# A change to a kernel

A Trainium2 kernel in Tile. Each change is traced through the code before it is run; then its result is given, and at the end why.

## The inputs

The reference program's inputs, by name, type and shape:

~~~text
x: float32 [4096, 512]
adj: int32 [4096, 4096]
L0_gnn_W: float32 [8, 512, 64]
L0_gnn_a: float32 [8, 128, 1]
L1_gnn_W1: float32 [8, 512, 64]
L1_gnn_a1: float32 [8, 128]
L1_gnn_Wo: float32 [512, 512]
L1_gnn_ao: float32 [1024]
L1_gnn_lin1_w: float32 [512, 1024]
L1_gnn_lin1_b: float32 [1024]
L1_gnn_lin2_w: float32 [1024, 512]
L1_gnn_lin2_b: float32 [512]
~~~

## The kernel

This version passes the check below. Parts that the changes do not touch are left out, as marked.

~~~python
import math
from contextlib import ExitStack
import concourse.bass as bass
import concourse.tile as tile
from concourse import mybir
from concourse.bass import ts
from concourse.masks import make_identity
from concourse._compat import with_exitstack
F32 = mybir.dt.float32
BF16 = mybir.dt.bfloat16
I32 = mybir.dt.int32
U8 = mybir.dt.uint8
# ... lines 13 to 16 left out
PSUM = bass.MemoryType.PSUM
DRAM = bass.MemoryType.DRAM
P = 128
N = 4096
F = 512
NT = N // P
NB = 512
NBLK = N // NB
NJ = NB // P
FC = F // P
G = 2
MG = 8
HID = 1024
HC = HID // P
HF = F // 2
ALPHA = 0.2
EPS = 1e-5
BIAS = -127.0
HS = 8
# ... lines 36 to 46 stand in the diff
def tail(lam, k):
    p = math.exp(-lam)
    for i in range(k):
        p *= lam / (i + 1)
    total = 0.0
    for i in range(k, k + 60):
        total += p
        p *= lam / (i + 1)
    return total
class Part:
    def __init__(self, t, lo, hi, last):
        self.t, self.lo, self.hi, self.last = t, lo, hi, last
        top = t * P
        r = 3 if t == 0 else 1
        self.segs = []
        j = lo
        while j < hi:
            lim = min(hi, (j // 1024 + 1) * 1024)
            lam, k = 0.0, j
            while k < lim:
                more = lam + rate(top, k)
                if k - j >= 8 * r and tail(more, 8 * r) > 3e-7:
                    break
                lam, k = more, k + 1
            if 0 < lim - k < 8:
                k = lim - 8
            self.segs.append((j, k - j, r))
            j = k
        lam = sum(rate(top, j) for j in range(lo, hi))
        k = 8
        while tail(lam, k) > 2e-6:
            k += 8
        self.k = k
        lams = [
            sum(rate(n, j) for n in range(top + h * HN, top + (h + 1) * HN) for j in range(lo, hi))
            for h in range(2)
        ]
        room = lambda lam: math.ceil((lam + 4.2 * math.sqrt(lam)) / P)
        self.n = room(sum(lams))
# ... lines 86 to 92 stand in the diff
        size = min(max(1, round(self.n / steps / 2)), GC // 2)
        for _ in range(steps - 1):
            assert a + size <= self.off and b - size >= self.chunks[0]
            out.append(([(a, size), (b - size, size)], list(range(size)), list(range(size, 2 * size))))
            a, b = a + size, b - size
        assert b - a <= GC
        out.append((
            [(a, b - a)],
            list(range(min(self.chunks[0], b) - a)),
            list(range(max(self.off, a) - a, b - a)),
        ))
        return out
# ... lines 105 to 111 stand in the diff
        self.aug = heads > 1
        self.width = dim + 1 if self.aug else dim
@with_exitstack
def dense_path(
    ctx: ExitStack,
    tc: tile.TileContext,
    x: bass.AP,
    adj: bass.AP,
    adj_t: bass.AP,
# ... lines 121 to 131 left out
):
# ... lines 133 to 135 left out
    st2 = Stage("l2", 1, 512, dest_first=True)
    const = ctx.enter_context(tc.tile_pool(name="const", bufs=1))
    dram = ctx.enter_context(tc.tile_pool(name="dram", bufs=1, space=DRAM))
    ident = const.tile([P, P], F32, name="ident")
    make_identity(nc, ident)
    ones = const.tile([P, P], F32, name="ones")
    nc.gpsimd.memset(ones, 1.0)
    eps = const.tile([P, 1], F32, name="eps")
    nc.gpsimd.memset(eps, EPS)
    mask_d = dram.tile([N, N], U8, name="mask_d")
    mask_t_d = dram.tile([NBLK, P, NT, NB], I8, name="mask_t_d")
    x1_d = dram.tile([N, F], F32, name="x1_d")
    for st in (st0, st1, st2):
        hs = st.heads
        st.h_d = dram.tile([N, hs * st.width], F32, name=f"h_{st.name}")
        st.d_row = dram.tile([hs * NT, P], F32, name=f"drow_{st.name}")
        st.u_row = dram.tile([hs * NT, P], F32, name=f"urow_{st.name}")
        st.v_row = dram.tile([hs * NT, P], F32, name=f"vrow_{st.name}")
        st.s = const.tile([P, hs, NT], F32, name=f"s_{st.name}")
        st.d = const.tile([P, hs, NT], F32, name=f"d_{st.name}")
        st.d2 = const.tile([P, hs, NT], F32, name=f"d2_{st.name}")
    def row_of(rows, h, lo, n):
        flat = rows.rearrange("a b -> (a b)")
        return flat[h * N + lo : h * N + lo + n].partition_broadcast(P)
    def load_projection(pool, st, w, a):
# ... lines 161 to 165 left out
        with tc.tile_pool(name=f"wload_{st.name}", bufs=2) as wp:
            for side in range(2):
                ab = wp.tile([P, hs, dm], F32, name="ab")
                nc.sync.dma_start(ab, a[:, ts(side, dm)].partition_broadcast(P))
                at = side if st.dest_first else 1 - side
                for c in range(FC):
                    prod = wp.tile([P, hs, dm], F32, name="prod")
                    nc.vector.tensor_mul(prod, w_sb[:, c], ab)
                    nc.vector.tensor_reduce(wa[:, c, at, :], prod, AX.X, OP.add)
# ... lines 175 to 183 left out
        ph = ps.tile([P, hs, dm], F32, name="ph")
# ... lines 185 to 196 left out
    def to_rows(sb, ps, cols, rows, hs):
        flat = cols.rearrange("p h t -> p (h t)")
        total = hs * NT
        for lo in range(0, total, P):
            n = min(P, total - lo)
            pr = ps.tile([P, P], F32, name="pr")
            nc.tensor.transpose(pr[:n, :], flat[:, lo : lo + n], ident)
            rsb = sb.tile([P, P], F32, name="rsb")
            nc.vector.tensor_copy(rsb[:n, :], pr[:n, :])
            nc.sync.dma_start(rows[lo : lo + n, :], rsb[:n, :])
    def row_shifts(st, first):
        hs = st.heads
        with tc.tile_pool(name=f"mx_{st.name}", bufs=1) as big, tc.tile_pool(
            name=f"mx2_{st.name}", bufs=2
        ) as sb, tc.tile_pool(name=f"mxp_{st.name}", bufs=2, space=PSUM) as ps:
# ... lines 212 to 214 left out
            for h in range(hs):
                t = big.tile([P, N], F32, name=f"db{h}")
                nc.sync.dma_start(t, row_of(st.d_row, h, 0, N))
# ... lines 218 to 220 left out
                db.append(t)
                dmin.append(lo)
            mx = big.tile([P, hs, NT], F32, name="mx")
            for t in range(NT):
                mk = sb.tile([P, N], U8, name="mk")
                if first:
                    raw = sb.tile([P, N], I32, name="raw")
# ... lines 228 to 232 left out
                for h in range(hs):
                    junk = big.tile([P, N], BF16, name="junk")
# ... lines 235 to 241 left out
            for h in range(hs):
                nc.vector.scalar_tensor_tensor(
                    z[:, h], mx[:, h], dmin[h], st.s[:, h], op0=OP.add, op1=OP.add
# ... lines 245 to 259 left out
    def column_sums(pool, ps, st, hsb):
# ... lines 261 to 263 left out
        for lo in range(0, w, step):
            pc = ps.tile([P, step], F32, name="pc")
            for c in range(NT):
                nc.tensor.matmul(
                    pc, ones, hsb[:, c, lo : lo + step], start=(c == 0), stop=(c == NT - 1)
# ... lines 269 to 271 left out
    def load_mask(pool, stage, b, first):
        tiles = []
        for g in range(NT // MG):
            mk = pool.tile([P, MG, NB], I8, name="mkt", bufs=6 if first else 5)
            if first:
# ... lines 277 to 292 left out
            tiles.append(mk)
        return tiles
    def weights(sb, st, masks, h, b):
# ... lines 296 to 299 left out
        for c in range(0, NT, G):
            lg = sb.tile([P, G, NB], F32, name="lg")
            for i in range(G):
                low = sb.tile([P, NB], F32, name="low")
                nc.scalar.activation(low, vb, AF.Identity, bias=st.d2[:, h, c + i : c + i + 1])
                nc.vector.scalar_tensor_tensor(
                    lg[:, i, :], ub, st.d[:, h, c + i : c + i + 1], low, op0=OP.add, op1=OP.max
                )
            mk = masks[c // MG][:, c % MG : c % MG + G, :]
            nc.vector.scalar_tensor_tensor(lg, lg, 0.0, mk, op0=OP.min, op1=OP.add)
            pw = sb.tile([P, G, NB], F32, name="pw")
            nc.scalar.activation(pw, lg, AF.Exp)
            yield c, pw
    def elu(sb, t):
        ex = sb.tile([P, F], F32, name="ex")
        nc.vector.tensor_scalar_min(ex, t, 0.0)
        nc.scalar.activation(ex, ex, AF.Exp)
        nc.vector.scalar_tensor_tensor(t, ex, -1.0, t, op0=OP.add, op1=OP.max)
    def layernorm(sb, tiles, dst):
        mv = sb.tile([P, NJ, 2], F32, name="mv")
        for j in range(NJ):
# ... lines 321 to 323 left out
        sd = sb.tile([P, NJ], F32, name="sd")
        nc.scalar.activation(sd, mv[:, :, 1], AF.Sqrt, bias=eps)
        nc.vector.reciprocal(sd, sd)
        for j in range(NJ):
# ... lines 328 to 330 left out
    def heads_attention(st, first, nxt, proj_of, finish):
        hs, dm, w = st.heads, st.dim, st.width
        with ExitStack() as pools:
            big = pools.enter_context(tc.tile_pool(name=f"big_{st.name}", bufs=1))
            proj = load_projection(big, nxt, *proj_of)
            sb = pools.enter_context(tc.tile_pool(name=f"sb_{st.name}", bufs=2))
            wk = pools.enter_context(tc.tile_pool(name=f"wk_{st.name}", bufs=3))
            pacc = pools.enter_context(tc.tile_pool(name=f"acc_{st.name}", bufs=2, space=PSUM))
            ps = pools.enter_context(tc.tile_pool(name=f"ps_{st.name}", bufs=1, space=PSUM))
            hsb = load_h(big, st)
            cs = column_sums(big, ps, st, hsb).rearrange("p (h w) -> p h w", h=hs)
            for b in range(NBLK):
                masks = load_mask(sb, sb, b, first)
                num = big.tile([P, NJ, hs, w], F32, name="num")
                for h in range(hs):
                    acc = pacc.tile([w, NB], F32, name="acc")
                    for c, pw in weights(wk, st, masks, h, b):
# ... lines 348 to 357 left out
                    po = pacc.tile([P, NJ, P], F32, name="po")
                    for j in range(NJ):
                        nc.tensor.transpose(po[:, j, :w], ot[:, ts(j, P)], ident[:w, :w])
                    nc.scalar.copy(num[:, :, h, :], po[:, :, :w])
                o = big.tile([P, NJ, F], F32, name="o")
                for j in range(NJ):
# ... lines 364 to 367 left out
                    nc.gpsimd.tensor_mul(fix, cs, none[:, :, None].to_broadcast([P, hs, w]))
# ... lines 369 to 371 left out
                    nc.gpsimd.tensor_mul(
                        o[:, j, :].rearrange("p (h o) -> p h o", h=hs),
                        nj[:, :, :dm],
                        rd[:, :, None].to_broadcast([P, hs, dm]),
                    )
                finish(sb, o, b)
                for j in range(NJ):
                    project(sb, ps, nxt, proj, o[:, j, :], b * NJ + j)
    def finish0(sb, o, b):
        for j in range(NJ):
            xr = sb.tile([P, F], F32, name="xr")
            nc.sync.dma_start(xr, x[ts(b * NJ + j, P), :])
            nc.gpsimd.tensor_add(o[:, j, :], o[:, j, :], xr)
        tiles = [o[:, j, :] for j in range(NJ)]
        layernorm(sb, tiles, tiles)
        for j in range(NJ):
            nc.sync.dma_start(x1_d[ts(b * NJ + j, P), :], tiles[j])
    def finish1(sb, o, b):
        for j in range(NJ):
            elu(sb, o[:, j, :])
    with tc.tile_pool(name="pre1", bufs=1) as big, tc.tile_pool(name="pre", bufs=3) as sb, \
            tc.tile_pool(name="prep", bufs=2, space=PSUM) as ps:
        proj = load_projection(big, st0, w0, a0)
        for t in range(NT):
            xr = sb.tile([P, F], F32, name="xr")
            nc.sync.dma_start(xr, x[ts(t, P), :])
            project(sb, ps, st0, proj, xr, t)
    row_shifts(st0, first=True)
    heads_attention(st0, True, st1, (w1, a1), finish0)
    row_shifts(st1, first=False)
    heads_attention(st1, False, st2, (wo, ao), finish1)
    st = st2
    row_shifts(st, first=False)
    with tc.tile_pool(name="big_l2", bufs=1) as big, tc.tile_pool(name="sb_l2", bufs=2) as sb, \
            tc.tile_pool(name="wk_l2", bufs=2) as wk, \
            tc.tile_pool(name="acc_l2", bufs=1, space=PSUM) as pacc, \
            tc.tile_pool(name="ps_l2", bufs=1, space=PSUM) as ps:
# ... lines 409 to 430 left out
        for b in range(NBLK):
# ... lines 432 to 451 left out
            nc.vector.scalar_tensor_tensor(rd, none, float(N), den, op0=OP.mult, op1=OP.add)
            nc.vector.reciprocal(rd, rd)
            ht = big.tile([P, FC, NB], F32, tag="ht", name="ht")
            for c in range(FC):
                g = ht[:, c, :]
                nc.vector.scalar_tensor_tensor(
                    g, none, cs[:, c : c + 1], acc[c], op0=OP.mult, op1=OP.add
# ... lines 459 to 469 left out
            y = big.tile([P, NJ, F], F32, tag="ht", name="y")
            for j in range(NJ):
                xr = sb.tile([P, F], F32, name="xr")
                nc.sync.dma_start(xr, x1_d[ts(b * NJ + j, P), :])
                nc.gpsimd.tensor_add(xr, xr, l2b)
                p2 = ps.tile([P, F], F32, name="pc")
# ... lines 476 to 480 left out
            tiles = [y[:, j, :] for j in range(NJ)]
            layernorm(sb, tiles, tiles)
            for j in range(NJ):
                nc.sync.dma_start(out[ts(b * NJ + j, P), :], tiles[j])
@with_exitstack
def sparse_path(
    ctx: ExitStack,
# ... lines 488 to 502 left out
):
    nc = tc.nc
    pts = parts()
    for n, p in enumerate(pts):
        p.first = sum(q.n for q in pts[:n])
        p.at = sum(q.blocks for q in pts[:n])
    total = sum(p.n for p in pts)
    blocks_ = sum(p.blocks for p in pts)
    most = max(p.blocks for p in pts)
# ... lines 512 to 514 left out
    const = ctx.enter_context(tc.tile_pool(name="sconst", bufs=1))
    dram = ctx.enter_context(tc.tile_pool(name="sdram", bufs=1, space=DRAM))
# ... lines 517 to 521 left out
    ones = const.tile([P, 1], F32, name="s_ones")
    nc.gpsimd.memset(ones, 1.0)
    share = const.tile([P, 1], F32, name="s_share")
    nc.gpsimd.memset(share, 1.0 / N)
# ... lines 526 to 538 left out
    class Stage2:
        def __init__(self, name, heads, dim, dest_first):
            self.name, self.heads, self.dim, self.dest_first = name, heads, dim, dest_first
            self.row = F + heads if heads > 1 else F + 2
            self.part = HF + heads // 2
            self.wide = HF + heads
            self.table = dram.tile([N + 1, self.row], F32, name=f"table_{name}")
            self.s = const.tile([P, NT, heads], F32, name=f"ss_{name}")
            self.s3 = const.tile([P, NT, 2, 3, heads], BF16, name=f"s3_{name}")
            self.xparts = const.tile([P, FC, NT], F32, name=f"xparts_{name}")
    st0 = Stage2("t0", 8, 64, dest_first=False)
    st1 = Stage2("t1", 8, 64, dest_first=True)
    st2 = Stage2("t2", 1, 512, dest_first=True)
    x1_d = dram.tile([N, F], F32, name="sx1_d")
    def load_projection(pool, st, w, a):
        hs, dm = st.heads, st.dim
        st.w = pool.tile([P, FC, 2, st.wide], F32, name=f"sw_{st.name}")
        for c in range(FC):
            for j in range(2):
                mine = st.w[:, c, j, :HF]
                if hs > 1:
                    nc.sync.dma_start(
                        mine.rearrange("p (k o) -> p k o", o=dm),
                        w[ts(j, hs // 2), ts(c, P), :].rearrange("k f o -> f k o"),
                    )
                else:
                    nc.sync.dma_start(mine, w[0, ts(c, P), ts(j, HF)])
        with tc.tile_pool(name=f"swload_{st.name}", bufs=2) as wp:
            for side in range(2):
                ab = wp.tile([P, hs, dm], F32, name="sab")
                nc.sync.dma_start(ab, a[:, ts(side, dm)].partition_broadcast(P))
                d = (side == 1) == st.dest_first
                for c in range(FC):
# ... lines 572 to 575 left out
                    if hs > 1:
                        at = HF if d else HF + hs // 2
                        nc.vector.tensor_reduce(
                            st.w[:, c, :, at : at + hs // 2],
                            prod.rearrange("p j (h d) -> p j h d", d=dm), AX.X, OP.add,
                        )
                    else:
                        nc.vector.tensor_reduce(st.w[:, c, int(d), HF:], prod, AX.XY, OP.add)
    def turn_in(sb, ps, st, src, t):
# ... lines 585 to 588 left out
        for c in range(FC):
            nc.scalar.activation(
                xt[:, c, :], pt[:, c, :], AF.Copy, accum_out=st.xparts[:, c, t : t + 1]
            )
        return xt
    def project_in(ps, st, columns, n=P):
        halves = []
        for j in range(2):
            ph = ps.tile([P, st.wide], F32, name="ph")
            for c in range(FC):
                nc.tensor.matmul(ph[:n], columns(c), st.w[:, c, j], start=(c == 0), stop=(c == FC - 1))
            halves.append(ph)
        return halves
    def project_out(sb, st, halves, t, n=P):
        hs = st.heads
        hrow = sb.tile([P, F + HS], F32, name="hrow")[:n, : st.row]
        if hs == 1:
            nc.scalar.copy(hrow[:, 0:1], ones[:n])
        for j, ph in enumerate(halves):
# ... lines 608 to 610 left out
        nc.sync.dma_start(st.table[t * P : t * P + n, :], hrow)
        st.hrow = hrow
# ... lines 613 to 617 left out
    def split_s(sb, st, lo, n):
        shape = [P, n, 2, st.heads]
        s2 = sb.tile([P, 8, 2, HS], F32, name="s2")[:, :n, :, : st.heads]
        nc.vector.tensor_tensor(
            s2,
            st.s[:, lo : lo + n, None, :].to_broadcast(shape),
            half[:, None, :, None].to_broadcast(shape),
            op=OP.mult,
        )
        part = st.s3[:, lo : lo + n]
        nc.vector.tensor_copy(part[:, :, :, 0, :], s2)
        nc.vector.tensor_sub(s2, s2, part[:, :, :, 0, :])
        nc.vector.tensor_copy(part[:, :, :, 1, :], s2)
        nc.vector.tensor_sub(part[:, :, :, 2, :], s2, part[:, :, :, 1, :])
    def project_mean(sb, ps, st):
        mean = sb.tile([P, FC], F32, name="mean")
        nc.vector.tensor_reduce(mean, st.xparts, AX.X, OP.add)
        nc.vector.tensor_scalar_mul(mean, mean, 1.0 / N)
        project_out(sb, st, project_in(ps, st, lambda c: mean[:, c : c + 1], 1), NT, 1)
    def mean_of_all_but(pool, ps, st, t):
        rest = pool.tile([P, 2, FC], F32, name="rest_mean")
        for i, (lo, hi) in enumerate(((0, t), (t + 1, NT))):
            if lo < hi:
                nc.vector.tensor_reduce(rest[:, i], st.xparts[:, :, lo:hi], AX.X, OP.add)
            else:
                nc.vector.memset(rest[:, i], 0.0)
        nc.vector.tensor_add(rest[:, 0], rest[:, 0], rest[:, 1])
        nc.vector.tensor_scalar_mul(rest[:, 0], rest[:, 0], 1.0 / N)
        halves = project_in(ps, st, lambda c: rest[:, 0, c : c + 1], 1)
        mrow = pool.tile([1, F + HS], F32, name="mrow")[:, : st.row]
        if st.heads == 1:
            nc.scalar.copy(mrow[:, 0:1], ones[:1])
        for j, ph in enumerate(halves):
            part = HF + st.heads // 2 if st.heads > 1 else HF + j
            at = j * st.part if st.heads > 1 else 1 + j * HF
            nc.scalar.copy(mrow[:, at : at + part], ph[:1, :part])
        return mrow
    def finish_mean(ps, st, mrow):
        lo = 0 if st.heads > 1 else 1
        mid = st.row // 2
        for a, b in ((lo, mid), (mid, st.row)):
            pm = ps.tile([P, st.wide], F32, name="ph")
            nc.tensor.matmul(pm[:1, : b - a], share, st.hrow[:, a:b], start=True, stop=True)
            nc.vector.tensor_add(mrow[:, a:b], mrow[:, a:b], pm[:1, : b - a])
        nc.sync.dma_start(st.table[N : N + 1, :], mrow)
    def edge_constants(big):
# ... lines 664 to 668 left out
        places = big.tile([P, N // KW, P], BF16, name="places")
# ... lines 670 to 672 left out
        for w in range(1, N // KW):
            nc.gpsimd.memset(places[64:65, w], w * KW / 8192)
        iota_e = big.tile([P, most * P], F32, name="iota_e")
        nc.gpsimd.iota(iota_e, [[1, most * P]], base=0, channel_multiplier=0, allow_small_or_imprecise_dtypes=True)
# ... lines 677 to 687 left out
        before = big.tile([P, P], F32, name="before")
# ... lines 689 to 693 left out
        after = big.tile([P, P], F32, name="after")
# ... lines 695 to 700 left out
        for i, value in enumerate((-8192.0, 2.0**-14 - 1.0)):
            tile_ = big.tile([P, 1], F32, name=f"value{i}")
            nc.gpsimd.memset(tile_, value)
            values.append(tile_)
        def by_parts(name, of, rows=slice(0, P), rest=None):
            out_ = big.tile([P, len(pts)], F32, name=name)
            if rest is not None:
                nc.gpsimd.memset(out_, rest)
            v = 0
            while v < len(pts):
                e = v
                while e < len(pts) and of(pts[e]) == of(pts[v]):
                    e += 1
                nc.gpsimd.memset(out_[rows, v:e], float(of(pts[v])))
                v = e
            return out_
        others = slice(HN, P)
        mids = by_parts("mids", lambda p: 0.5 - p.chunks[1] * P, others, 0.5)
        ends_at = by_parts("ends_at", lambda p: -p.n * P, others, 0.0)
        return frac, places, iota_e, iota_k, row1, own_b, before, values, mids, ends_at, by_parts
    def signs_of(sb, t, pieces=1):
        raw = sb.tile([P, N], I32, name="raw", bufs=2)
        sg = sb.tile([P, N], BF16, name="sg")
        w = N // pieces
# ... lines 725 to 728 left out
        return sg
    def find_edges(big, sb, ps, pk, constants, sg, beside):
        frac, places, iota_e, iota_k, row1, own_b, before, (less, under), mids, ends_at, by_parts = constants
        nv = len(pts)
        over = big.tile([P, 4, nv], F32, name="over")
        degs = big.tile([P, nv], F32, name="degs")
        counts = big.tile([P, nv], F32, name="counts")
        starts = big.tile([P, nv], F32, name="starts")
        ends = big.tile([P, nv], F32, name="ends")
# ... lines 738 to 744 stand in the diff
            at = 0
            for w0_ in range(p.lo // 1024 * 1024, p.hi, 1024):
                a, b = max(w0_, p.lo), min(w0_ + 1024, p.hi)
                key = pk.tile([P, 1024], F32, name="key")
                for j in [a] + list(range((a // KW + 1) * KW, b, KW)):
                    e, w = min(b, (j // KW + 1) * KW), j // KW
                    out_ = key[:, j - w0_ : e - w0_]
                    nc.tensor.matmul(out_, ident_b, sg[:, j:e], start=True, stop=False)
                    nc.tensor.matmul(out_, places[:, w], frac[:, j - w * KW : e - w * KW], start=False, stop=True)
                for j, n, r in p.segs:
                    if not a <= j < b:
                        continue
                    part = key[:, j - w0_ : j - w0_ + n]
# ... lines 758 to 767 left out
            skip = sum(n <= r8 for _, n, _ in p.segs)
            last = cand.rearrange("p (s e) -> p s e", e=r8)[:, skip:, r8 - 1]
            nc.vector.tensor_reduce(over[:, 0, v : v + 1], last, AX.X, OP.max)
# ... lines 771 to 778 left out
            nc.scalar.activation(qs[:, :k], lst, AF.Identity, bias=less, scale=8192.0)
# ... lines 780 to 783 left out
            nc.gpsimd.tensor_scalar(deg, balance, 0.5, k / 2, op0=OP.mult, op1=OP.add)
# ... lines 785 to 788 left out
            elif not p.last:
                nc.gpsimd.tensor_copy(degsum, deg)
            if p.last:
# ... lines 792 to 794 left out
                nc.gpsimd.tensor_scalar(mean[:, 2:3], sum_, 0.5, float(N), op0=OP.is_lt, op1=OP.mult)
# ... lines 796 to 801 left out
            prs = ps.tile([P, 1], F32, name="prs", tag="small")
            nc.tensor.matmul(prs, before, deg, start=True, stop=True)
            nc.scalar.activation(qs[:, k:], prs, AF.Identity, bias=ends_at[:, v : v + 1], scale=-1.0)
            lim = sb.tile([P, 1], F32, name="lim")
            nc.gpsimd.tensor_sub(lim, deg, mids[:, v : v + 1])
            first = starts[:, v : v + 1]
            nc.scalar.activation(first, prs, AF.Identity, bias=mids[:, v : v + 1], scale=-1.0)
            nc.scalar.activation(ends[:, v : v + 1], prs, AF.Identity, bias=lim)
            wide = p.blocks * P
            here = s1[:, p.at * P : p.at * P + wide]
            sides = sb.tile([P, 2, most * P], BF16, name="sides")[:, :, :wide]
            nc.scalar.activation(sides[:, 0], iota_e[:, :wide], AF.Sign, bias=first)
            nc.scalar.activation(sides[:, 1], iota_e[:, :wide], AF.Sign, bias=ends[:, v : v + 1], scale=-1.0)
# ... lines 815 to 818 left out
            shape = [P, 2, k + 1]
            for h in range(2):
                nc.scalar.activation(rhs[:, h, : k + 1], qs, AF.Copy, scale=half[:, h : h + 1])
            nc.gpsimd.tensor_mul(q2, qs[:, None, :].to_broadcast(shape), half[:, :, None].to_broadcast(shape))
# ... lines 823 to 825 left out
            for lo in range(0, nch, per):
                m = min(per, nch - lo)
                pl = ps.tile([P, m, k + 2], F32, name="pl")
                nc.tensor.matmul(
                    pl, ident_b, own_b[:, None, kmax - k :].to_broadcast([P, m, k + 2]), start=True, stop=False
                )
                last = None
                for block, groups, chunks in blocks_in(p, lo, m):
                    for of, w in ((rhs, k + 2), (rest, k + 1)):
                        if last:
                            nc.tensor.matmul(*last, start=False, stop=False)
                        last = pl[:, chunks, :w], s1[:, ts(p.at + block, P)], of[:, groups, :w]
                nc.tensor.matmul(*last, start=False, stop=True)
                cs = slice(c0 + lo, c0 + lo + m)
# ... lines 840 to 843 left out
                if k < 100:
                    shape = [P, m, k]
                    nc.vector.tensor_tensor(
                        sel, iota_k[:, lo : lo + m, :k], pl[:, :, k : k + 1].to_broadcast(shape), op=OP.is_equal
                    )
                    nc.vector.tensor_tensor(sel, sel, pl[:, :, :k], op=OP.mult)
                    nc.vector.tensor_reduce(src, sel, AX.X, OP.add)
# ... lines 851 to 859 left out
                nc.gpsimd.tensor_scalar(past, nl[:, cs], -0.5, 2.0 * N, op0=OP.is_lt, op1=OP.mult)
                nc.gpsimd.tensor_add(past, past, src)
                nc.gpsimd.tensor_copy(idx[:, cs], past)
            if p.last:
                beside(t)
        nc.vector.tensor_tensor(over[:, 1], degs, by_parts("room_k", lambda p: p.k - 0.5), op=OP.is_gt)
        groups = by_parts("room_n", lambda p: p.chunks[0] * P)
        nc.gpsimd.memset(groups[HN:], 2.0 * N * longest)
# ... lines 868 to 872 left out
        pt = ps.tile([P, nv], F32, name="pt_n", tag="small")
        nc.tensor.matmul(pt[:1], ones, counts, start=True, stop=True)
        full = big.tile([1, nv], F32, name="full")
        nc.vector.tensor_tensor(full, pt[:1], by_parts("room", lambda p: p.n * P)[:1], op=OP.is_gt)
        nc.gpsimd.memset(worst[:, 1:2], 0.0)
        nc.vector.tensor_reduce(worst[:1, 1:2], full, AX.X, OP.max)
        nc.vector.tensor_add(worst[:, 0:1], worst[:, 0:1], worst[:, 1:2])
        pf = ps.tile([P, 1], F32, name="prs", tag="small")
        nc.tensor.matmul(pf[:1], worst[:, 0:1], ones, start=True, stop=True)
        nc.vector.tensor_copy(flag, pf[:1])
    def blocks_in(p, lo, m):
# ... lines 884 to 898 stand in the diff
        def pick(self, a, base=0):
            at = 0
            for first, n in self.runs:
                yield slice(at, at + n), a[:, first - base : first - base + n]
                at += n
    def units_of(order):
# ... lines 905 to 916 stand in the diff
    class Attention:
        def __init__(self, st, gp, wk, pacc, ps):
# ... lines 919 to 932 stand in the diff
            st, hs = self.st, self.st.heads
            base, n = parts_of(t)[0].first, sum(p.n for p in parts_of(t))
            wide = n > WIDE
            for name, of in (("s", self.s), ("ls", self.ls)):
                of[t] = self.wk.tile(
                    [P, widest if wide else WIDE, hs], F32, name=f"{name}{hs}",
                    tag=f"{name}w" if wide else name, bufs=1 if wide else 3,
                )[:, :n]
            def scores(p, lo):
                pss = self.ps.tile([P, 20, 3, hs], F32, name="pss")
                m = min(20, p.n - lo)
                nc.tensor.matmul(
                    pss[:, :m], ident_b,
                    hole[:, p.first + lo : p.first + lo + m, :, None].to_broadcast([P, m, 3, hs]),
                    start=True, stop=False,
                )
                todo = blocks_in(p, lo, m)
                for block, groups, chunks in todo:
                    nc.tensor.matmul(
                        pss[:, chunks].rearrange("p m a h -> p m (a h)"),
                        s1[:, ts(p.at + block, P)],
                        st.s3[:, t, groups].rearrange("p g a h -> p g (a h)"),
                        start=False, stop=(block, groups, chunks) == todo[-1],
                    )
                return p.first - base + lo, pss[:, :m]
            def collect(lo, pss):
                nc.vector.tensor_reduce(
                    self.s[t][:, lo : lo + pss.shape[1]], pss.rearrange("p m a h -> p m h a"), AX.X, OP.add
# ... lines 961 to 964 left out
            last = scores(*cuts[-1])
            def rest():
                collect(*last)
                flat = self.s[t].rearrange("p m h -> p (m h)")
                nc.vector.scalar_tensor_tensor(
                    self.ls[t].rearrange("p m h -> p (m h)"), flat, ALPHA, flat, op0=OP.mult, op1=OP.max
                )
            return rest
        def weights(self, u):
            hs, base = self.st.heads, parts_of(u.t)[0].first
            z = self.wk.tile([P, GC, hs], F32, name="z")[:, : u.n]
# ... lines 976 to 978 left out
            else:
                d, by = u.g[:, : u.n, F + 1 : self.st.row], lambda a: a
# ... lines 981 to 986 left out
            if hs > 1:
                nc.scalar.activation(d, zd, AF.Exp)
                u.wp = self.ps.tile([P, GC, hs], F32, name="wp")
                nc.scalar.activation(u.wp[:, : u.n], z, AF.Exp)
            else:
                u.w = self.wk.tile([P, GC, hs], F32, name="w")
                nc.scalar.activation(u.w[:, : u.n], z, AF.Exp)
        def add(self, u):
            hs, n = self.st.heads, u.n
            if u.first:
                self.acc[u.t] = self.pacc.tile([P, 2, F], F32, name="acc")
                left = [sum(p.chunks[h] for p in pts if p.t == u.t) for h in range(2)]
                self.seen[u.t] = [0, 0], left
            sm = self.wk.tile([P, most_slots, HN], F32, name="sm")
            node = {k: nl[:, c : c + 1] for k, c in enumerate(u.chunks)}
            seen, left = self.seen[u.t]
            todo, at = [], 0
            for g, slots in enumerate(u.slots):
                of_g = iota_n[:, g * HN : (g + 1) * HN]
                if hs > 1:
                    k, n_ = slots[0], len(slots)
                    c = u.chunks[k]
                    assert u.chunks[k : k + n_] == list(range(c, c + n_))
                    shape = [P, n_, HN]
                    nc.vector.tensor_tensor(
                        sm[:, at : at + n_],
                        of_g[:, None, :].to_broadcast(shape),
                        nl[:, c : c + n_, None].to_broadcast(shape),
                        op=OP.is_equal,
                    )
                for i, k in enumerate(slots):
# ... lines 1018 to 1022 left out
                    todo.append((i, g, k, at + i, seen[g] == 1, seen[g] == left[g]))
                at += len(slots)
            todo.sort(key=lambda x: x[:2])
            acc, part = self.acc[u.t], self.st.part
            if hs > 1:
# ... lines 1028 to 1030 left out
                nc.vector.tensor_mul(body, body, wp[:, :, :, None].to_broadcast(body.shape))
                ways = [(acc[:, j, :part], lambda k, j=j: halves[:, 2 * k + j]) for j in range(2)]
            else:
                ways = [
                    (acc[:, 0, : HF + 1], lambda k: u.g[:, k, : HF + 1]),
                    (acc[:, 1, 1 : HF + 1], lambda k: u.g[:, k, HF + 1 : F + 1]),
                ]
            for m in sorted({x[0] for x in todo}):
                for out_, rows in ways:
                    for i, g, k, slot, start, stop in todo:
                        if i == m:
                            nc.tensor.matmul(
                                out_[g * HN : (g + 1) * HN], sm[:, slot], rows(k), start=start, stop=stop
# ... lines 1044 to 1054 left out
        def normal(self, sb, t):
            o = sb.tile([P, F], F32, name="o")
            acc, rd = self.acc.pop(t), self.den.pop(t)
            if self.st.heads > 1:
                shape = [P, 2, HS // 2, DM]
                nc.vector.tensor_tensor(
                    o.rearrange("p (j h w) -> p j h w", j=2, w=DM),
                    acc[:, :, :HF].rearrange("p j (h w) -> p j h w", w=DM),
                    rd.rearrange("p (j h) -> p j h", j=2)[:, :, :, None].to_broadcast(shape),
# ... lines 1064 to 1070 left out
    def elu(sb, o):
        ex = sb.tile([P, F], F32, name="ex")
        nc.scalar.activation(ex, o, AF.Relu, scale=-1.0)
        nc.scalar.activation(ex, ex, AF.Exp, scale=-1.0)
        return lambda: nc.vector.scalar_tensor_tensor(o, ex, -1.0, o, op0=OP.add, op1=OP.max)
    def layernorm(sb, y):
# ... lines 1077 to 1079 left out
        nc.vector.bn_aggr(mv, bs)
        rs = sb.tile([P, 2], F32, name="rstd")
        lg, r = rs[:, 0:1], rs[:, 1:2]
        nc.scalar.activation(lg, mv[:, 1:2], AF.Ln, bias=eps)
        nc.scalar.activation(r, lg, AF.Exp, scale=-0.5)
        def rest():
            nc.vector.scalar_tensor_tensor(lg, mv[:, 1:2], EPS, r, op0=OP.add, op1=OP.mult)
            nc.vector.scalar_tensor_tensor(lg, lg, -0.5, r, op0=OP.mult, op1=OP.mult)
            nc.vector.scalar_tensor_tensor(r, lg, 1.5, r, op0=OP.add, op1=OP.mult)
# ... lines 1089 to 1095 stand in the diff
                tc.tile_pool(name=f"hq_{st.name}", bufs=2, space=PSUM, reuse_waits="tile") as ps, \
                tc.manual_schedule():
# ... lines 1098 to 1108 stand in the diff
            at.weights(units[0])
            def divide(t):
                at.inverse(sb, t)
                o = at.normal(sb, t)
                return norm, t, o, finish(o, t, extra.pop(t))
            def norm(t, o, rest):
                rest()
                xt = turn_in(pp, ps, nxt, o, t)
                return project, t, xt
            def project(t, xt):
# ... lines 1119 to 1127 stand in the diff
                        ways.remove(way)
# ... lines 1129 to 1135 stand in the diff
                if u.first and pos + 2 < NT:
                    spread = at.spread(order[pos + 2])
                    extra[order[pos + 2]] = fetch(order[pos + 2])
                run(project)
                if i + 1 < len(units):
                    at.weights(units[i + 1])
# ... lines 1142 to 1153 stand in the diff
                    spread()
            ways.append((divide, order[-1]))
            while ways:
                for of in (project, split, rows, norm, divide):
                    run(of)
            finish_mean(ps, nxt, mrow)
    layers = ctx.enter_context(ExitStack())
    late = layers.enter_context(tc.tile_pool(name="late", bufs=1, side="right"))
    with ExitStack() as pools:
        big = pools.enter_context(tc.tile_pool(name="eb", bufs=1))
        sb = pools.enter_context(tc.tile_pool(name="es", bufs=2))
        sg0 = signs_of(sb, 0, 8)
        constants = edge_constants(big)
        load_projection(big, st0, w0, a0)
        ps = pools.enter_context(tc.tile_pool(name="ep", bufs=1, space=PSUM))
        pp = pools.enter_context(tc.tile_pool(name="eq", bufs=2, space=PSUM))
        pk = pools.enter_context(tc.tile_pool(name="ek", bufs=2, space=PSUM))
        def beside(t):
            xr = sb.tile([P, F], F32, name="xr")
            nc.sync.dma_start(xr, x[ts(t, P), :])
            xt = turn_in(sb, pp, st0, xr, t)
            project_out(sb, st0, project_in(pp, st0, lambda c: xt[:, c, :]), t)
            if t % 8 == 7:
                split_s(sb, st0, t - 7, 8)
            if t == 8:
                load_projection(late, st1, w1, a1)
            if t == 16:
# ... lines 1181 to 1190 stand in the diff
        return xr
    def finish0(o, t, xr):
        nc.vector.tensor_add(o, o, xr)
        norm = layernorm(sb, o)
        def rest():
            norm()
            nc.sync.dma_start(x1_d[ts(t, P), :], o)
        return rest
# ... lines 1199 to 1221 stand in the diff
        nc.sync.dma_start(l2w, lin2_w.rearrange("(c p) o -> p c o", p=P))
        l1b_r = big.tile([HC, P], F32, name="sl1b_r")
        nc.sync.dma_start(l1b_r, lin1_b.rearrange("(c p) -> c p", p=P))
        l2b = big.tile([P, F], F32, name="sl2b")
        nc.sync.dma_start(l2b, lin2_b.partition_broadcast(P))
        hts, hids, ready, open_ = {}, {}, [], []
        def fold(t):
            o = at.normal(sb, t)
            elu(sb, o)()
            return o
        def turn(t, o):
            b = next(b for b, block in enumerate(blocks) if t in block)
            j, nb = blocks[b].index(t), len(blocks[b])
            if j == 0:
                while any(r[1] == b - 2 and r[0] is first_dense for r in ready):
# ... lines 1237 to 1246 left out
        def piece():
            close()
            of, *what = ready.pop(0)
            of(*what)
        def close():
            while open_:
                open_.pop(0)()
        def first_dense(b, ks):
            if 0 in ks:
                hids[b] = big.tile([P, HC, NB], F32, name="shid")
            for k in ks:
                n = len(blocks[b]) * P
# ... lines 1259 to 1264 left out
        def second_dense(b, j):
            t = blocks[b][j]
            xr = sb.tile([P, F], F32, name="xr", bufs=3)
            nc.sync.dma_start(xr, x1_d[ts(t, P), :])
            nc.vector.tensor_add(xr, xr, l2b)
            p2 = ps.tile([P, F], F32, name="p2", tag="p", bufs=2)
# ... lines 1271 to 1278 left out
            open_.append(rest)
        for t in order[:2]:
            at.spread(t)()
        at.weights(units[0])
# ... lines 1283 to 1286 left out
        pace = {t: 0.0 for t in blocks[0]}
        for last, block in zip(blocks, blocks[1:]):
            chunks = sum(u.n for u in units if u.t in block)
            pace.update((t, 2 * len(last) / chunks) for t in block)
        due, folded = 0.0, None
        for i, u in enumerate(units):
            pos = order.index(u.t)
            spread = at.spread(order[pos + 2]) if u.first and pos + 2 < NT else None
            if folded:
                turn(*folded)
                folded = None
            if i + 1 < len(units):
                at.weights(units[i + 1])
# ... lines 1300 to 1307 stand in the diff
            if spread:
                spread()
            due = min(due + u.n * pace[u.t], 2.5)
            while due >= 1 and ready:
                due -= 1
                piece()
        if folded:
            turn(*folded)
        at.inverse(sb, order[-1])
        turn(order[-1], fold(order[-1]))
        while ready:
# ... lines 1319 to 1321 left out
def gat_stack_kernel(
    ctx: ExitStack,
# ... lines 1324 to 1328 left out
):
    nc = tc.nc
    keep = ctx.enter_context(tc.tile_pool(name="keep", bufs=1))
    flag = keep.tile([1, 1], I32, name="flag")
    sparse_path(tc, flag, x, adj, *rest)
    full = nc.values_load(flag[0:1, 0:1], min_val=0, max_val=P, skip_runtime_bounds_check_because="a sum of 128 zeros and ones")
    with tc.If(full > 0):
        dense_path(tc, x, adj, adj_t, *rest)
def kernel(**inputs):
# ... lines 1338 to 1358 left out
    for name, a in host.items():
        a = np.ascontiguousarray(a)
        arrays[f"in_{name}_dram"] = a
        args.append(
            nc.dram_tensor(f"in_{name}_dram", a.shape, mybir.dt.from_np(a.dtype), kind="ExternalInput").ap()
        )
    args.append(nc.dram_tensor("out_0_dram", (N, F), F32, kind="ExternalOutput").ap())
# ... lines 1366 to 1369 left out
~~~

## The check

Each version is built for the chip and then run in the instruction-level simulator with its race detector on. The run must end, and the outputs must be finite and agree with the reference within bounds. A version can fail by a data race, a semaphore race, a deadlock, NaN or inf, wrong values, a read of memory that it has not written, or a refusal by the build. The simulator fills memory that was never written with NaN and refuses most reads of bytes that still belong to an earlier tile. Tile gives a tile its slot at its first write; tiles of one tag take their slots in the order in which the code first writes them, while other ready work may be reordered; a deadlock over slots is found when the kernel is built. The race detector takes semaphore waits and drains, with what follows from them, as order. Queue order serves between TensorE's matmuls and transposes, except in the row-tile case below; on another engine it does not order a compute instruction's write after an earlier compute instruction's read, whatever the distance. It also counts as data races, when nothing orders them, two engines on one PSUM bank and 32-partition quadrant, reads included; two matmuls from different row tiles of one tiling mode into one bank and quadrant; and two Pool instructions in which different Q7 cores both read or both write the same 16 partitions, the cores being counted from each operand's start partition. A wait on an engine's compute instruction covers its earlier compute instructions. Most reads of SBUF or PSUM bytes last written under another tensor's name are refused, padding included.

## Change 1, to the kernel above

~~~diff
--- before.py
+++ after.py
@@ -36,11 +36,15 @@
 DM = 64
 HN = P // 2
 GC = 6
-GB = 7
+GB = 6
+GL = 6
 KW = 512
 FAR = -1e30
+FIRST = [16, 17, 18, 19, 24, 25]
+LATE = 26 * P
+ORDER = FIRST + [20, 21, 22, 23] + list(range(15, -1, -1)) + list(range(26, NT))
 WIDE = 21
-GT = 4
+GT = 3
 RATE = 0.00195312 / (sum((i + 1) ** -0.5 for i in range(N)) / N) ** 2
 def rate(n, j):
     return min(1.0, RATE / math.sqrt((n + 1) * (j + 1)))
@@ -86,7 +90,7 @@
         self.chunks = [min(room(lam), self.n) for lam in lams]
         self.blocks = max(self.chunks)
         self.off = self.n - self.chunks[1]
-        assert self.off > 0 and self.chunks[0] + self.chunks[1] >= self.n
+        assert self.chunks[0] + self.chunks[1] >= self.n
     def units(self):
         a, b, out = 0, self.n, []
         steps = math.ceil(self.n / GC)
@@ -105,7 +109,9 @@
 def parts():
     cuts = [0, 256, 1024, 2304, N]
     out = [Part(0, a, b, b == N) for a, b in zip(cuts, cuts[1:])]
-    return out + [Part(t, 0, N, True) for t in range(1, NT)]
+    for t in range(1, NT):
+        out += [Part(t, 0, LATE, False), Part(t, LATE, N, True)] if t in FIRST else [Part(t, 0, N, True)]
+    return out
 class Stage:
     def __init__(self, name, heads, dim, dest_first):
         self.name, self.heads, self.dim, self.dest_first = name, heads, dim, dest_first
@@ -738,7 +744,7 @@
         degsum = big.tile([P, 1], F32, name="degsum")
         for v, p in enumerate(pts):
             t, k, c0, nch = p.t, p.k, p.first, p.n
-            if t > 0:
+            if t > 0 and p.lo == 0:
                 sg = signs_of(sb, t)
             size = sum(8 * r for _, _, r in p.segs)
             cand = sb.tile([P, size], F32, name="cand", bufs=1 if t == 0 else 2, tag="cand0" if t == 0 else "cand")
@@ -884,15 +890,16 @@
         out = []
         for i in range(p.blocks):
             mine = [(g, c - lo) for g, c in enumerate((i, p.off + i)) if i < p.chunks[g] and lo <= c < lo + m]
-            if len(mine) == 2:
+            if len(mine) == 2 and p.off:
                 out.append((i, slice(0, 2), slice(mine[0][1], mine[1][1] + 1, p.off)))
-            elif mine:
-                g, c = mine[0]
-                out.append((i, slice(g, g + 1), slice(c, c + 1)))
+            else:
+                out += [(i, slice(g, g + 1), slice(c, c + 1)) for g, c in mine]
         return out
     class Unit:
-        def __init__(self, t, runs, slots):
-            self.t, self.runs, self.slots = t, runs, slots
+        def __init__(self, p, runs, slots):
+            self.t, self.runs, self.slots = p.t, runs, slots
+            self.late = p.lo == LATE
+            self.rows = N + 1 if p.last else p.hi
             self.chunks = [c for first, n in runs for c in range(first, first + n)]
             self.n = len(self.chunks)
             self.first = self.last = False
@@ -905,12 +912,27 @@
         units = []
         for t in order:
             own = [
-                Unit(t, [(p.first + i, n) for i, n in runs], slots)
+                Unit(p, [(p.first + i, n) for i, n in runs], slots)
                 for p in pts if p.t == t for runs, *slots in p.units()
             ]
             own[0].first = own[-1].last = True
             units += own
         return units
+    class Gathering:
+        def __init__(self, units, buffers):
+            most = max(u.n for u in units if u.late)
+            ahead = [u for u in units if u.t in FIRST][: 2 * buffers]
+            ahead.sort(key=lambda u: u.late)
+            self.todo = ahead + [u for u in units if u not in ahead]
+            self.free = [buffers, GL]
+            assert most == 1
+        def go(self, gather, done=None):
+            if done:
+                self.free[done.late] += 1
+            while self.todo and self.free[self.todo[0].late]:
+                u = self.todo.pop(0)
+                self.free[u.late] -= 1
+                gather(u)
     def parts_of(t):
         return [p for p in pts if p.t == t]
     most_slots = max(len(u.slots[0]) + len(u.slots[1]) for u in units_of(range(NT)))
@@ -919,14 +941,14 @@
             self.st, self.gp, self.wk, self.pacc, self.ps = st, gp, wk, pacc, ps
             self.s, self.ls, self.acc, self.den, self.seen = {}, {}, {}, {}, {}
         def gather(self, u):
-            u.g = self.gp.tile([P, GC, F + HS], F32, name="g")
+            u.g = small.tile([P, 1, F + HS], F32, name="gl") if u.late else self.gp()
             for k, c in enumerate(u.chunks):
                 nc.gpsimd.indirect_dma_start(
                     out=u.g[:, k, : self.st.row],
                     out_offset=None,
-                    in_=self.st.table[:, :],
+                    in_=self.st.table[: u.rows, :],
                     in_offset=bass.IndirectOffsetOnAxis(ap=idx[:, c : c + 1], axis=0),
-                    bounds_check=N,
+                    bounds_check=u.rows - 1,
                     oob_is_err=False,
                 )
         def spread(self, t):
@@ -1089,7 +1111,7 @@
             nc.vector.tensor_scalar(y, y, mv[:, 0:1], r, op0=OP.subtract, op1=OP.mult)
         return rest
     def heads_layer(gp, wk, sb, pp, st, nxt, fetch, finish, clear):
-        order = list(range(NT - 1, -1, -1))
+        order = ORDER
         units = units_of(order)
         with tc.tile_pool(name=f"ha_{st.name}", bufs=2, space=PSUM, reuse_waits="tile") as pacc, \
                 tc.tile_pool(name=f"hp_{st.name}", bufs=1, space=PSUM, reuse_waits="tile") as one, \
@@ -1098,11 +1120,12 @@
             at = Attention(st, gp, wk, pacc, one)
             extra = {}
             if clear:
-                for _ in range(GB):
-                    g = gp.tile([P, GC * (F + HS)], F32, name="g")
-                    nc.scalar.activation(g, ones.to_broadcast(g.shape), AF.Copy, scale=0.0)
-            for u in units[:GB]:
-                at.gather(u)
+                for i in range(GB + GL):
+                    g = gp() if i < GB else small.tile([P, 1, F + HS], F32, name="gl")
+                    flat = g.rearrange("p k f -> p (k f)")
+                    nc.scalar.activation(flat, ones.to_broadcast(flat.shape), AF.Copy, scale=0.0)
+            gathers = Gathering(units, GB)
+            gathers.go(at.gather)
             for t in order[:2]:
                 at.spread(t)()
                 extra[t] = fetch(t)
@@ -1119,9 +1142,11 @@
                 return rows, t, project_in(ps, nxt, lambda c: xt[:, c, :])
             def rows(t, halves):
                 project_out(pp, nxt, halves, t)
-                return (split, t) if t % 8 == 0 else None
-            def split(t):
-                split_s(pp, nxt, t, 8)
+                out_.add(t)
+                lo = t // 8 * 8
+                return (split, lo) if out_.issuperset(range(lo, lo + 8)) else None
+            def split(lo):
+                split_s(pp, nxt, lo, 8)
             def run(of):
                 for way in list(ways):
                     if way[0] is of:
@@ -1129,7 +1154,7 @@
                         nxt_ = of(*way[1:])
                         if nxt_:
                             ways.append(nxt_)
-            ways = []
+            ways, out_ = [], set()
             for i, u in enumerate(units):
                 pos = order.index(u.t)
                 spread = None
@@ -1142,12 +1167,12 @@
                 if i == len(units) - 1:
                     mrow = mean_of_all_but(pp, ps, nxt, u.t)
                 at.add(u)
-                if i + GB < len(units):
-                    at.gather(units[i + GB])
+                gathers.go(at.gather, u)
                 run(split)
                 run(rows)
                 run(norm)
                 if u.first and pos > 0:
+                    assert units[i - 1].last
                     ways.append((divide, order[pos - 1]))
                     run(divide)
                 if spread:
@@ -1181,10 +1206,16 @@
                 load_projection(late, st2, wo, ao)
         find_edges(big, sb, ps, pk, constants, sg0, beside)
         project_mean(sb, pp, st0)
+    keep = ctx.enter_context(tc.tile_pool(name="lk", bufs=GT, reuse_waits="tile"))
+    small = ctx.enter_context(tc.tile_pool(name="ll", bufs=GL, reuse_waits="tile"))
     wk = ctx.enter_context(tc.tile_pool(name="lw", bufs=3, reuse_waits="tile"))
     sb = ctx.enter_context(tc.tile_pool(name="ls", bufs=2, reuse_waits="tile"))
     pp = layers.enter_context(tc.tile_pool(name="lp", bufs=2, side="right", reuse_waits="tile"))
-    gp = layers.enter_context(tc.tile_pool(name="lg", bufs=GB, side="right", reuse_waits="tile"))
+    more = layers.enter_context(tc.tile_pool(name="lg", bufs=GB - GT, side="right", reuse_waits="tile"))
+    turns = [0]
+    def gp():
+        turns[0] += 1
+        return (keep if (turns[0] - 1) % GB < GT else more).tile([P, GC, F + HS], F32, name="g")
     def fetch0(t):
         xr = sb.tile([P, F], F32, name="xr", bufs=3)
         nc.sync.dma_start(xr, x[ts(t, P), :])
@@ -1199,23 +1230,17 @@
     heads_layer(gp, wk, sb, pp, st0, st1, fetch0, finish0, True)
     heads_layer(gp, wk, sb, pp, st1, st2, lambda t: None, lambda o, t, _: elu(sb, o), False)
     layers.close()
-    with tc.tile_pool(name="tg", bufs=GT, side="right", reuse_waits="tile") as gp, \
-            tc.tile_pool(name="tb", bufs=1, side="right", reuse_waits="tile") as big, \
+    with tc.tile_pool(name="tb", bufs=1, side="right", reuse_waits="tile") as big, \
             tc.tile_pool(name="ta", bufs=2, space=PSUM, reuse_waits="tile") as pacc, \
             tc.tile_pool(name="tp", bufs=1, space=PSUM, reuse_waits="tile") as ps, tc.manual_schedule():
-        few = NT - 12
-        blocks = [[NT - 1, NT - 2], [NT - 3 - i for i in range(NJ)]]
-        blocks += [[1 + b, few // 2 - b, few // 2 + 1 + b, few - b] for b in range(few // NJ)]
-        blocks.insert(3, [NT - 9, 0, NT - 8, NT - 7])
-        blocks.append([NT - 10, NT - 11])
+        blocks = [FIRST[:2], FIRST[2:], [20, 21, 22, 23], [31, 0, 30, 29]]
+        blocks += [[1, 14, 15, 26], [2, 13, 8, 10], [3, 12, 5, 9], [4, 11, 6, 7], [27, 28]]
         assert sorted(sum(blocks, [])) == list(range(NT))
         order = [t for block in blocks for t in block]
         units = units_of(order)
-        at = Attention(st2, gp, wk, pacc, ps)
-        for _ in range(GT):
-            nc.gpsimd.memset(gp.tile([P, GC, F + HS], F32, name="g"), 0.0)
-        for u in units[:GT]:
-            at.gather(u)
+        at = Attention(st2, lambda: keep.tile([P, GC, F + HS], F32, name="g"), wk, pacc, ps)
+        gathers = Gathering(units, GT)
+        gathers.go(at.gather)
         l1w = big.tile([P, FC, HID], F32, name="sl1w")
         nc.sync.dma_start(l1w, lin1_w.rearrange("(c p) o -> p c o", p=P))
         l2w = big.tile([P, HC, F], F32, name="sl2w")
@@ -1300,8 +1325,7 @@
             if u.first and pos > 0:
                 at.inverse(sb, order[pos - 1])
             at.add(u)
-            if i + GT < len(units):
-                at.gather(units[i + GT])
+            gathers.go(at.gather, u)
             close()
             if u.first and pos > 0:
                 folded = order[pos - 1], fold(order[pos - 1])
~~~

### Trace

**Step 1. The diff, hunk by hunk.**
- Constants: GB 7→6, GL=6, FIRST, LATE=26·128=3328, ORDER, GT 4→3.
- `Part`: the assert on `off > 0` is dropped.
- `parts()`: tiles in FIRST get two parts, [0,3328) and [3328,4096).
- `find_edges`: signs are loaded only where `p.lo == 0`.
- `blocks_in`: two groups may fall on one chunk.
- `Unit`: takes the part and gains `late` and `rows`. `Gathering` is new, with counters `free`.
- `gather`: a `gl` tile or `gp()`, table rows `[: u.rows]`, bound `u.rows - 1`.
- `heads_layer`: order 31..0 becomes ORDER. Clearing covers `g` and `gl`; `split` waits for eight tiles.
- Pools: `lk` (3), `ll` (6), `lg` (3). Layer 3 loses its own pool and its memsets, and has new blocks.

**Step 2. Sizes of the new parts.** RATE = 0.00195312/0.030895² ≈ 2.046. For t=16 the row sum is 2(√2176−√2048)=2.786.
- Late part: column sum 2(64−57.69)=12.62, so lam≈72 and n=ceil((72+35.6)/128)=1. Its chunks are [1,1], off=0, blocks=1.
- Main part: 113.9·2.786·2.046≈649, and (649+107)/128=5.9 gives n=6, one unit. For t=24 and 25, n=5.
- `assert most == 1` and `chunks[0] + chunks[1] >= self.n` hold.

**Step 3. Does off=0 break `blocks_in`?** For i=0, `mine` is [(0,0),(1,0)]. A stepped slice with step 0 would be illegal, but `len(mine) == 2 and p.off` is false, so two entries are emitted: (0, slice(0,1), slice(0,1)) and (0, slice(1,2), slice(0,1)). Both accumulate onto chunk 0. Only the second equals `todo[-1]`, so `stop` comes once. Slots are [0],[0], and `left` sums 1 more per half. This is sound.

**Step 4. Key windows for the late part.** `w0_`=3072, a=3328, b=4096. The matmuls write key columns 256:512 (bank 0) and 512:1024 (bank 1). The expected count per row is at most 0.571 and tail(0.571, 8)≈1.7e-7 < 3e-7, so the one segment is (3328,768,1), read at 256:1024. Those bytes are all written. k=8 and size=8. `sg` from the main part is still the same variable. Lines 785 to 794, which fold degrees over parts, are partly left out; nothing is claimed of them.

**Step 5. Can the ring of gather buffers cross?** Clearing takes turns 0 to 5: three from `keep`, three from `more`. The stable sort keeps mains in unit order and lates in unit order. At most six mains are outstanding, and any six consecutive turns are three of each pool. In layers 1 and 2 `ahead` is the 12 FIRST units: six `g`, six `gl`, then `todo[0]` is tile 20 with `free[0]`=0. After unit 0, tile 20 is gathered. In layer 3, `ahead` is the mains of 16, 17, 18 and their lates; after unit 0 the main and late of 19 go out. `weights(units[i+1])` always finds its `g`. No slot cycle appears.

**Step 6. Are the shortened tables safe?** Main parts index columns below 3328, and padding gets `2.0 * N` added, so it is beyond the bound and skipped. Rows below 3328 come from tiles 0 to 25. Skipped rows keep earlier bytes of `g` or `gl`, cleared in layer 1 under the same names. Layer 3 uses the same `keep` and `small` pools, so its missing memset leaves finite bytes, which `sm` should weight by zero.

**Step 7. Space.** Old gather pools: 7·12480=87360 bytes. New: 6·12480 + 6·2080 = 87360. Layer 3: 4·12480=49920 against 3·12480+12480=49920. Only `s1` and the index columns grow, by a block or so of 256 bytes per FIRST tile; the total cannot be formed.

**Step 8. The new end of the order.** ORDER ends 26,27,28,29,30,31. For t=31 the row sum is 2(64−62.99)=2.016, lam≈522, and (522+96)/128=4.8 gives n=5, one unit. Tile 30 likewise has one unit. The old order ended at tile 0, whose four parts give many units. Does anything count on that?

`if i == len(units) - 1: mrow = mean_of_all_but(pp, ps, nxt, u.t)` runs before `at.add(u)`. With t=31 it reduces `st.xparts[:, :, 0:31]`; the second range (32,32) takes the memset. The writer of column t is `turn_in(pp, ps, nxt, o, t)`, called in `norm(t)`, which follows `divide(t)`.

By hand, with one unit each:
- Unit of tile 29: after `add`, `run(norm)` handles tile 27; then `divide(28)` leaves norm(28).
- Unit of tile 30: `run(norm)` handles 28, writing column 28; then `divide(29)` leaves norm(29).
- Unit of tile 31, the last: `run(project)`, no further weights, then `mean_of_all_but(31)`. norm(29) is still pending, and `divide(30)` is not appended until after `at.add(u)`.

So columns 29 and 30 of `xparts_t1` have had no write when the VectorE reduce is emitted.

**Step 9. Does any earlier write fill those columns?** `xparts_t1` is a `const` tile made once, and the printed code writes it only through `accum_out=st.xparts[:, c, t : t + 1]`. `beside` fills st0's tile, not st1's. Lines 1142 to 1153 stand in the diff, and lines 1136 to 1141 are printed, so no hidden run comes between. Tile derives dependencies from code order: the later write waits for this read, never the reverse. In the old order, tile 0's many units let `norm(1)` run well before the last unit. The new `assert units[i - 1].last` does not test this.

**Step 10. Remaining places.** `split` fires once each group of eight is out; the group of 24 completes with tile 31 in the drain loop. `st.hrow` at `finish_mean` is tile 31's, matching the excluded tile. The layer 3 blocks list all 32 tiles once, and they start with FIRST, as `ahead` needs.

**Step 11. Weighing.** The part split, buffer rings and stale rows hold. The certain fault is the reduce over `xparts` columns 29 and 30, never written before it, at the end of the first heads layer on every schedule. The simulator holds NaN there. The forecast is a failure by a read of memory never written; the same event might be reported as NaN.

Verdict before the run: it reads memory that it has not written, or goes out of bounds (chance of passing: 5 in 100).

### Result

The version deadlocked.

~~~text
DeadlockException: Deadlock detected!
Tile ph_10094 (needed by I-10095, InstMatmult from kernel.py::605) is waiting for a slot of tag 'ph' (without tag= or offset=, a tile's tag is its name) of pool 'hq_t0' (bufs=2); all of that tag's slots are held by ph_10079, ph_10084.
Tile g_10367 (needed by I-10370, InstDMACopy from kernel.py::946) is waiting for a slot of tag 'g' (without tag= or offset=, a tile's tag is its name) of pool 'lk' (bufs=3); all of that tag's slots are held by g_10275, g_10351, g_9725.
If the tiles on a line above must be live at the same time, raise bufs= for their tag or give some of them another tag.
  line 1390, in kernel: with tile.TileContext(nc) as tc:
~~~

## Trying a fix

Line one of the message is the root: `ph_10094` of pool `hq_t0` waits at the matmul of `project_in`, and `ph_10079` and `ph_10084` hold both slots. Since ORDER ends in one-unit tiles, `norm(28)` runs at tile 30's unit. At tile 31's unit `run(project)` fills both `ph` slots for tile 28. `mean_of_all_but` then asks for a third, but their readers come with `run(rows)`, after it on TensorE's path. Line two, `g_10367` in pool `lk`, is likely the next layer's gather queued behind that stop. Tile 0's many units used to drain this pipeline. This repair makes the call with both slots free and, by steps 8 and 9, with columns 29 and 30 of `xparts` written. Only after the drain loop do both hold; the new ORDER, which the shortened tables want, stays.

~~~diff
--- before.py
+++ after.py
@@ -1165,6 +1165,4 @@
                 if i + 1 < len(units):
                     at.weights(units[i + 1])
-                if i == len(units) - 1:
-                    mrow = mean_of_all_but(pp, ps, nxt, u.t)
                 at.add(u)
                 gathers.go(at.gather, u)
@@ -1182,4 +1180,5 @@
                 for of in (project, split, rows, norm, divide):
                     run(of)
+            mrow = mean_of_all_but(pp, ps, nxt, order[-1])
             finish_mean(ps, nxt, mrow)
     layers = ctx.enter_context(ExitStack())
~~~

After `while ways`, every `rows` has read its two `ph` tiles and every `norm` has written its `xparts` column, so the mean row finds free slots and complete inputs in both heads layers. `st.hrow` is still tile 31's, since `mean_of_all_but` takes no `hrow`. No tile or pool grows. What remains is a fault the deadlock hid, in the split edge lists, whose degree lines are partly left out, or in layer 3's new order; that keeps the chance below certain. Chance of passing: 77 in 100.

The patched version passed the check.

The run confirms that the mean row fits after the drain. It was not run on a chip, and nothing tested the `xparts` order alone. The patch cures the fault. "Only after the drain loop do both hold" is false: both first hold inside it, once `norm(30)` has run in its first round, after `rows(29)`. "On TensorE's path" is also wrong: the `ph` tiles are read in `project_out`, by left-out lines.

## Why change 1 failed

When a tile needs a slot of its tag and all of them are held, the last use of one of the holders must be able to happen without that tile. The message reports a breach of this rule: `ph_10094` waits, and `ph_10079` and `ph_10084` hold both slots. Under `tc.manual_schedule()` the reads that would free a `ph` slot stay behind the call that asks for a third one.

The old order ended at tile 0, whose four parts give several units. Tile 1's projection had been read before the last of them, so the same lines found `ph` free.

On a chip. The build stops while the instructions are being ordered, so no program exists and nothing reaches a chip.

The trace in hindsight. Step 8 stopped at the right call but followed only one of its operands. It wrote "`run(project)`, no further weights, then `mean_of_all_but(31)`" without saying that this `run(project)` leaves two `ph` tiles unread. The mean was assumed to need only `xparts`. Its line `halves = project_in(ps, st, ...)`, the pool's `bufs=2` and `run(rows)` after the call show the shortage.

Step 5 counted slots for the gather buffers alone, and no step counted `ph`. Step 11 then ranked a simulator fault first, although a slot deadlock stops the build before it.

The finding of steps 8 and 9 stands by the code, not run: at that call columns 29 and 30 of st1's `xparts` are unwritten. The patched version does not have it, since all 32 tiles have been through `turn_in` when the drain loop ends. The recounted sizes of steps 2 and 4 and the pool bytes of step 7 agree. Step 7 is wrong on what else grows. The index columns do not: for each FIRST tile the `n` of the two parts add up to the `n` of the undivided tile, 7 for tiles 16 to 19 and 6 for tiles 24 and 25. Besides `s1`, the tiles with one column per part, such as `over` and `degs`, do grow.

To carry over. When a reordering shortens the last stage of a software pipeline, list which steps are still pending at each special call near the end, and count the live tiles of every tag that the call allocates against its bufs, besides checking that its inputs are written.
